# A change to a kernel

A Trainium2 kernel in raw Bass. Each change is traced through the code before it is run; then its result is given, and at the end why.

## The inputs

From the reference program:

~~~python
kernel_name = 'mk_vit_tower_cls_d1_tok_img256_r4_bac19c'
~~~

The reference program's inputs, by name, type and shape:

~~~text
x: float32 [8, 64, 128, 64]
cls_tok: float32 [1, 1, 64]
L0_tok_W: float32 [64, 1152]
L0_attn_WQ: float32 [64, 64]
L0_attn_WK: float32 [64, 64]
L0_attn_WV: float32 [64, 64]
L0_ffn_Wr: float32 [64, 8]
L0_ffn_br: float32 [8]
L0_ffn_W1: float32 [8, 64, 64]
L0_ffn_b1: float32 [8, 64]
L0_ffn_g1: float32 [8, 64]
L0_ffn_be1: float32 [8, 64]
L0_ffn_m1: float32 [8, 64]
L0_ffn_v1: float32 [8, 64]
L0_ffn_W2: float32 [8, 64, 64]
L0_ffn_b2: float32 [8, 64]
L0_ffn_g2: float32 [8, 64]
L0_ffn_be2: float32 [8, 64]
L0_ffn_m2: float32 [8, 64]
L0_ffn_v2: float32 [8, 64]
L0_ffn_Wo: float32 [8, 64, 64]
L0_ffn_bo: float32 [8, 64]
~~~

## The kernel

This version passes the check below. Parts that the changes do not touch are left out, as marked.

~~~python
from contextlib import ExitStack
import numpy as np
import concourse.bass as bass
from concourse import mybir
F32 = mybir.dt.float32
F32R = mybir.dt.float32r
ALU = mybir.AluOpType
ACT = mybir.ActivationFunctionType
AX = mybir.AxisListType.X
NB, C, T, V = 8, 64, 128, 64
D = 64
NTOK = 16
PATCH = 16
STEP = 8
S = V * NTOK
# ... lines 16 to 21 left out
CH = 512
# ... lines 23 to 36 left out
def tower(nc, x, cls_tok, tok_W, WQ, WK, WV, Wr, br, W1, b1, g1, be1, m1, v1,
          W2, b2, g2, be2, m2, v2, Wo, bo, ident_in, dft_in, out):
    ctx = ExitStack()
    def sb(name, shape, dt=F32):
        return ctx.enter_context(nc.sbuf_tensor(name, shape, dt))
    def pb(name, shape, dt=F32):
        return ctx.enter_context(nc.psum_tensor(name, shape, dt))
    def sem(name):
        return ctx.enter_context(nc.semaphore(name))
    with ctx:
        XW = sb("XW", [128, NPAIR * (S + 128)])
        X1 = sb("X1", [128, 4096])
        X = [x_[:, 0:4096].rearrange("p (j r v) -> p j r v", j=16, r=4) for x_ in (XW, X1)]
        WB = XW[:, 0:4096].rearrange("p (e s) -> p e s", e=NEXP)
        Z = sb("Z", [128, S])
        Zv = Z[:, 0:CH].rearrange("p (v n) -> p v n", n=NTOK)
# ... lines 53 to 61 left out
        facc = sb("facc", [128, 1, CH])
        eT = [sb(f"eT{i}", [128, CH]) for i in range(2)]
# ... lines 64 to 67 left out
        PT = [sb(f"PT{g}", [128, 4 * (g + 1), CH]) for g in range(2)]
        UT = sb("UT", [128, CH])
        U2 = [sb("U0", [128, CH]), UT]
        half_m = UT
        pv = sb("pv", [128, QG, D])
        ot = sb("ot", [128, QG, D])
        E2T = sb("E2T", [128, NB, CH])
# ... lines 75 to 84 stand in the diff
        WVT = sb("WVT", [128, D])
        e0B = sb("e0B", [128, D])
        c0B = sb("c0B", [128, D])
        c1B = sb("c1B", [128, D])
        e0T = sb("e0T", [64, 128])
# ... lines 90 to 129 left out
        dgs, s2B = Hs[:, 0:CH], Hs[:, CH:CH + NPAIR * D]
# ... lines 131 to 133 left out
        sumO = xc2[:, 0:5, :]
        wT = EPs[:, 0:CH]
        wTc = EPs[0:NEXP, CH:CH + 128]
        e2tok = e232[:, :, :].rearrange("p (i c) d -> p c i d", c=2)
        O32 = [xc, xc2]
        t2 = [[PT[1][:, e, :] for e in range(NEXP)],
              [(EPs[:, CH * e:CH * e + CH] if e < 4 else t2b[:, e - 4, :]) for e in range(NEXP)]]
        yT = [UT, Z[:, 0:CH]]
        Sp = [pb(f"Sp{i}", [128, 2 * CH]) for i in range(2)]
        PTp = [pb(f"PTp{i}", [128, CH]) for i in range(2)]
        MM = pb("MM", [128, 2 * CH])
        M0, M1 = MM[:, 0:CH], MM[:, CH:2 * CH]
        L1p = [[Sp[i][:, CH * c:CH * c + CH] for c in range(2)] for i in range(2)]
        L2p = [[PTp[0][:, :], PTp[1][:, :]], L1p[0]]
        yP = [[M0, M1], L1p[1]]
        Q0, Q1 = L1p[1]
        ld_first, ld_w0, ld_w, ld_ffn, ld_bn, st_cls = (
            sem(n) for n in "ld_first ld_w0 ld_w ld_ffn ld_bn st_cls".split())
        ld_x = [sem(f"ld_x{q}") for q in range(2)]
        ld_xa = [sem(f"ld_xa{q}") for q in range(2)]
        eye2_done, turn_low, turn_high, turn_pad, wodd_ready, wevn_ready, odd_done = (
# ... lines 155 to 160 stand in the diff
            sem(n) for n in "e_done sr_ready sr_done r0_done".split())
        et_ready, et_done, g_ready, g0_done, g1_done = (
            sem(n) for n in "et_ready et_done g_ready g0_done g1_done".split())
        s_ready, negm_done, exp_done, tri_done, p_done, pt_ready, pt_done = (
            sem(n) for n in "s_ready negm_done exp_done tri_done p_done pt_ready pt_done".split())
        u_ready, u_done, o_ready, p0_arg, p0_exp, p0_done, tot_done, rinv_done = (
            sem(n) for n in "u_ready u_done o_ready p0_arg p0_exp p0_done tot_done rinv_done".split())
        left_done = sem("left_done")
        a0_done, ot_done, pv_done, pvs_done, h2_done = (
            sem(n) for n in "a0_done ot_done pv_done pvs_done h2_done".split())
        n2_sum, n2_mean, n2_cent, n2_sq, n2_ss, n2_var, n2_rstd = (
            sem(n) for n in "n2_sum n2_mean n2_cent n2_sq n2_ss n2_var n2_rstd".split())
        e2_done, facc_done, e2t_ready, e2t_done = (
            sem(n) for n in "e2_done facc_done e2t_ready e2t_done".split())
        passed_pool, passed_dve, passed_pe = (
            sem(n) for n in "passed_pool passed_dve passed_pe".split())
        l1_ready, h1_done, l2_ready, t_done = (
            sem(n) for n in "l1_ready h1_done l2_ready t_done".split())
        l3_ready, y_done, ysum_done, tr_ready, o_done, hw_done = (
            sem(n) for n in "l3_ready y_done ysum_done tr_ready o_done hw_done".split())
# ... lines 181 to 193 stand in the diff
            "pe_steps": """a_ready bn_T c_e0T bn_rows c_vec q_bo k_r0T q_bo t_u46 t_o46 t_u7 k_eT t_o7 c_l1 q_lf q_lg c_l2
                q_wT q_bc q_wb q_bc q_bc q_bc c_l3 c_tr""".split(),
        }
        pool_steps, act_steps, dve_steps, pe_steps = (sem(engine) for engine in once)
# ... lines 198 to 202 left out
        def at(value):
            return max(value, 0) if isinstance(value, int) else value
        def bc(ap, n):
            return ap.unsqueeze(2).to_broadcast([ap.shape[0], ap.shape[1], n])
        def bct(ap, n):
            return ap.unsqueeze(1).to_broadcast([ap.shape[0], n, ap.shape[1]])
        def Hb(b, t0=0, n=NT):
            return H[:, bass.ds(b, 1), t0 * D:(t0 + n) * D].rearrange("p a (t d) -> p (a t) d", d=D)
# ... lines 211 to 223 left out
        def _(sp):
            sp.dma_start(ident[:, :], ident_in).then_inc(ld_first, 16)
            for i in range(2):
                sp.dma_start(Wraw[64 * i:64 * i + 64, :, :],
                             tok_W[:, NF * C * i:NF * C * (i + 1)].rearrange("d (f c) -> d f c", c=C)).then_inc(ld_w0, 16)
            def load_first(b):
                src = x[b, :, :, :].rearrange("c (j h r) v -> c j h (r v)", h=2, r=4)
                for js, done in ((slice(0, 9), ld_xa[b]), (slice(9, 16), ld_x[b])):
                    for half in range(2):
                        sp.dma_start(X[b][64 * half:64 * half + 64, js, :, :].rearrange("p j r v -> p j (r v)"),
                                     src[:, js, half, :]).then_inc(done, 16)
            def load_x(b, q):
                sp.wait_ge(y_ready, at(b - 1))
                for half in range(2):
# ... lines 238 to 243 stand in the diff
                sp.dma_start(W1f[64 * half:64 * half + 64, :].rearrange("p (e h) -> p e h", e=NEXP),
                               W1.rearrange("e d h -> d e h")).then_inc(ld_ffn, 16)
            for half in range(2):
                sp.dma_start(W2f[64 * half:64 * half + 64, :, :],
                               W2.rearrange("(a s) h k -> s h a k", s=2)[half, :, :, :]).then_inc(ld_ffn, 16)
            sp.dma_start(Wof[0:64, :, :], Wo.rearrange("e h k -> h e k")).then_inc(ld_ffn, 16)
            for s in range(2):
                sp.dma_start(Wof[64:128, 1 - s:NEXP:2, :], Wo.rearrange("(a s) h k -> s h a k", s=2)[s, :, :, :]).then_inc(ld_ffn, 16)
            sp.wait_ge(pool_steps, nth("wr_z", 1))
            for c in range(2):
                sp.dma_start(WrB[64 * c:64 * c + 64, NEXP * c:NEXP * c + NEXP], Wr).then_inc(ld_ffn, 16)
            for c in range(2):
                sp.dma_start(bo2[NEXP * c:NEXP * c + NEXP, c, :], bo).then_inc(ld_ffn, 16)
            sp.dma_start(brB[:, :], br.rearrange("(a e) -> a e", a=1).to_broadcast([128, NEXP])).then_inc(ld_ffn, 16)
            with sp.Fori(1, NB // 2) as j:
                load_x(2 * j, 0)
                load_x(2 * j + 1, 1)
            def store(b, q):
                sp.wait_ge(o_done, at(b + 1))
                dst = out[bass.ds(b, 1), 1:1 + S, :].rearrange("a (t p) d -> p (a t) d", p=128)
                sp.dma_start(dst, O32[q][:, :, :]).then_inc(st_out[q], 16)
            sp.wait_ge(oc_done, 1)
            sp.dma_start(out[:, 0, :], Oc[:, :]).then_inc(st_cls, 16)
            with sp.Fori(0, NB // 2) as j:
                store(2 * j, 0)
                store(2 * j + 1, 1)
            sp.wait_ge(st_out[0], at(8 * NB))
            sp.wait_ge(st_out[1], at(8 * NB))
            sp.wait_ge(st_cls, 16)
        @block.gpsimd
        def _(pool):
            pool.memset(half_m[:, :], -0.5).then_inc(pool_steps, 1)
            pool.memset(onesf[:, :], 1.0).then_inc(pool_steps, 1)
# ... lines 277 to 282 stand in the diff
            pool.wait_ge(pool_steps, nth("bo_z", 1))
            pool.memset(WrB[:, :], 0.0).then_inc(pool_steps, 1)
            pool.memset(U2[0][:, 0:128], 0.0).then_inc(pool_steps, 1)
            pool.memset(facc[:, :, :], 0.0).then_inc(facc_done, 1)
            pool.wait_ge(ld_first, 32)
            pool.wait_ge(eye2_done, 1)
            pool.tensor_tensor(turn[:, 22:NANG, :], bct(eye2[:, :], NANG - 22), bc(dft[:, 22:NANG], D), ALU.mult).then_inc(turn_high, 1)
# ... lines 290 to 295 left out
            pool.wait_ge(pool_steps, nth("pick_made", 3))
            pool.wait_ge(dve_steps, nth("c_ss", 1))
            pool.tensor_scalar(st[:, 2, 0:1], st[:, 1, 0:1], 1.0 / D, EPS_LN, ALU.mult, ALU.add).then_inc(pool_steps, 1)
            pool.wait_ge(pool_steps, nth("c_var", 1))
            pool.wait_ge(pool_steps, nth("const_set", 1))
            pool.tensor_tensor(st[:, 3, 0:1], st[:, 2, 0:1], half_m[:, 0:1], ALU.pow).then_inc(pool_steps, 1)
            pool.wait_ge(act_steps, nth("bn_Tc", 1))
            pool.tensor_scalar(bn[:, 1, :, :], bn[:, 1, :, :], 1.0, EPS_BN, ALU.mult, ALU.add).then_inc(pool_steps, 1)
            pool.tensor_tensor(bn[:, 2, :, :], bn[:, 2, :, :], bn[:, 3, :, :], ALU.subtract).then_inc(pool_steps, 1)
            pool.wait_ge(pool_steps, nth("bn_var", 1))
            pool.tensor_tensor(bn[:, 1, :, :], bn[:, 1, :, :], half_m[:, 0:2 * NPAIR].rearrange("p (l a) -> p l a", l=2),
                               ALU.pow).then_inc(pool_steps, 1)
            pool.wait_ge(pool_steps, nth("bn_rstd", 1))
            pool.tensor_tensor(bn_s[:, :, :], bn[:, 1, :, :], bn[:, 0, :, :], ALU.mult).then_inc(pool_steps, 1)
            pool.wait_ge(pool_steps, nth("bn_scale", 1))
            pool.tensor_tensor(bn[:, 2, :, :], bn[:, 2, :, :], bn_s[:, :, :], ALU.mult).then_inc(pool_steps, 1)
            pool.wait_ge(pool_steps, nth("bn_ms", 1))
            pool.tensor_tensor(bn_c[:, :, :], bn[:, 2, :, :], bn[:, 4, :, :], ALU.add).then_inc(pool_steps, 1)
            pool.wait_ge(pool_steps, nth("bn_shift", 1))
# ... lines 315 to 318 left out
            def ln1_rstd(b):
                pool.wait_ge(n1_ss, at(b + 1))
                pool.sem_inc(passed_pool)
                pool.tensor_scalar(st[:, 2, :], st[:, 1, :], 1.0 / D, EPS_LN, ALU.mult, ALU.add).then_inc(n1_var, 1)
                pool.wait_ge(n1_var, at(b + 1))
                pool.sem_inc(passed_pool)
                pool.tensor_tensor(st[:, 3, :], st[:, 2, :], cst[:, 8:8 + NT], ALU.pow).then_inc(n1_rstd, 1)
            def tri(b, t):
                pool.wait_ge(exp_done, at(8 * b + t + 1))
                pool.sem_inc(passed_pool)
# ... lines 329 to 331 left out
            def add_rest(b, g):
                pool.wait_ge(a0_done, at(2 * b + g + 1))
                pool.sem_inc(passed_pool)
                pool.tensor_tensor(pv[:, :, :], bc(pz[:, 4, :], D), bct(v0B[:, :], QG), ALU.mult).then_inc(pv_done, 1)
                pool.wait_ge(pv_done, at(2 * b + g + 1))
                pool.sem_inc(passed_pool)
                hb = Hb(b, QG * g, QG)
                pool.tensor_tensor(hb, hb, pv[:, :, :], ALU.add).then_inc(pvs_done, 1)
                pool.wait_ge(ot_done, at(2 * b + g + 1))
                pool.sem_inc(passed_pool)
                pool.wait_ge(pvs_done, at(2 * b + g + 1))
                pool.sem_inc(passed_pool)
                pool.tensor_tensor(hb, hb, ot[:, :, :], ALU.add).then_inc(h2_done, 1)
            def ln2_rstd(b):
                pool.wait_ge(n2_ss, at(b + 1))
                pool.sem_inc(passed_pool)
                pool.tensor_scalar(st2[:, 2, :], st2[:, 1, :], 1.0 / D, EPS_LN, ALU.mult, ALU.add).then_inc(n2_var, 1)
                pool.wait_ge(n2_var, at(b + 1))
                pool.sem_inc(passed_pool)
                pool.tensor_tensor(st2[:, 3, :], st2[:, 2, :], cst[:, 8:8 + NT], ALU.pow).then_inc(n2_rstd, 1)
            def feat_sum(b):
                pool.wait_ge(e2t_done, at(b + 1))
                pool.sem_inc(passed_pool)
# ... lines 355 to 360 stand in the diff
            pool.wait_ge(ld_ffn, 16 * 12)
# ... lines 362 to 374 stand in the diff
                        if t == 5:
                            ln2_rstd(b - 1)
                        if t == 7 and not last:
                            feat_sum(b - 1)
                    if not last:
                        if t == 1 + late:
                            ln1_rstd(b + 1)
                    if t == 6 + late:
                        add_rest(b, 0)
                    if t == 4 and last:
                        class_h()
            def class_h():
# ... lines 387 to 389 left out
                pool.tensor_tensor(h2c[:, :], ccx[:, :], c0B[0:8, :], ALU.add).then_inc(pool_steps, 1)
            def class_rstd():
                pool.wait_ge(dve_steps, nth("k_ss", 1))
                pool.tensor_scalar(clsS[:, 10:11], clsS[:, 9:10], 1.0 / D, EPS_LN, ALU.mult, ALU.add).then_inc(pool_steps, 1)
# ... lines 394 to 403 stand in the diff
            pool.wait_ge(pv_done, 2 * NB)
            pool.tensor_tensor(last, last, pv[:, :, :], ALU.add).then_inc(pool_steps, 1)
            class_rstd()
            for name, half in (("A", slice(0, QG)), ("B", slice(QG, NT))):
                pool.wait_ge(dve_steps, nth("t_ss" + name, 1))
                pool.tensor_scalar(st2[:, 2, half], st2[:, 1, half], 1.0 / D, EPS_LN, ALU.mult, ALU.add).then_inc(pool_steps, 1)
                pool.wait_ge(pool_steps, nth("t_var" + name, 1))
                pool.tensor_tensor(st2[:, 3, half], st2[:, 2, half], cst[:, 8:8 + QG], ALU.pow).then_inc(pool_steps, 1)
            def resid(b, c):
                hb = Hb(b, QG * c, QG)
                pool.tensor_tensor(hb, hb, wob[:, QG * c:QG * c + QG, :], ALU.add).then_inc(hw_done, 1)
# ... lines 415 to 418 left out
            pool.tensor_tensor(h2c[:, :], h2c[:, :], wob[0:8, NT, :], ALU.add).then_inc(hw_done, 1)
            with pool.Fori(0, NB) as b:
# ... lines 421 to 423 left out
        def _(act):
            def copy(dst, src):
                return act.activation(dst, src, ACT.Copy)
# ... lines 427 to 433 left out
            copy(sumO[:, 0:4, :], Sp[0][:, 0:4 * D].rearrange("p (r d) -> p r d", d=D)).then_inc(odd_done, 1)
            copy(sumO[64:128, 4, :], Sp[0][64:128, 4 * D:5 * D]).then_inc(odd_done, 1)
            act.wait_ge(dve_steps, nth("c_cent", 1))
            act.activation(e0B[:, :], c1B[:, :], ACT.Square).then_inc(act_steps, 1)
            act.wait_ge(pe_steps, nth("a_ready", 1))
            for i in range(2):
                copy(A32[:, i, :], M1[:, 0:D]).then_inc(act_steps, 1)
            copy(AT32[:, :], M1[0:64, D:2 * D]).then_inc(act_steps, 1)
            copy(WVT[:, :], M1[:, 2 * D:3 * D]).then_inc(act_steps, 1)
            def z_copy(b):
# ... lines 444 to 449 stand in the diff
                    .then_inc(h_done, 1)
            def ln1_sq(b, q):
                act.wait_ge(n1_cent, at(b + 1))
                act.activation(sq[:, :, :], xc[:, :, :], ACT.Square).then_inc(n1_sq, 1)
            def et_copy(b, q):
                act.wait_ge(et_ready, at(b + 1))
                copy(eT[q][:, :], M1[:, :]).then_inc(et_done, 1)
# ... lines 457 to 461 left out
            def g_copy(b, q, first=False):
                act.wait_ge(g_ready, at(b + 1))
                if first:
                    copy(G[q][:, 0:CH], M1[:, :]).then_inc(g0_done, 1)
                copy(G[q][:, CH:S], PTp[0][:, :]).then_inc(g1_done, 1)
                if not first:
                    copy(G[q][:, 0:CH], M1[:, :]).then_inc(g0_done, 1)
# ... lines 469 to 485 left out
            def u_copy(b, g):
                act.wait_ge(u_ready, at(2 * b + g + 1))
                act.wait_ge(o_ready, at(2 * b + g - 1))
                if g == 0:
                    act.wait_ge(pool_steps, nth("u0_z", 1))
                    copy(U2[0][0:64, :], M1[0:64, :]).then_inc(u_done, 1)
                    copy(U2[0][64:128, 128:CH], M1[64:128, 128:CH]).then_inc(u_done, 1)
                else:
                    copy(U2[1][:, :], M1[:, :]).then_inc(u_done, 1)
# ... lines 495 to 501 left out
            def e2t_copy(b, bank):
                act.wait_ge(e2t_ready, at(b + 1))
                copy(E2T[:, bass.ds(b, 1), :], bank[:, :].unsqueeze(1)).then_inc(e2t_done, 1)
            def h1_first(p, c):
                act.wait_ge(l1_ready, 2 * p + c + 1)
                act.activation(h1[0][:, c, p, :], M0, ACT.Relu, bias=c1[:, p:p + 1], scale=s1[:, p:p + 1]).then_inc(h1_done, 1)
            z_copy(0)
            act.wait_ge(pe_steps, nth("bn_T", 1))
            copy(bn[:, :, :, :], M1[:, 320:360].rearrange("p (n l a) -> p n l a", n=5, l=2)).then_inc(act_steps, 1)
            h_copy(0)
            act.wait_ge(pe_steps, nth("c_e0T", 1))
            copy(e0T[:, :], M1[0:64, 3 * D:3 * D + 128]).then_inc(act_steps, 1)
            ln1_sq(0, 0)
            act.wait_ge(pe_steps, nth("bn_rows", 1))
            copy(s2B, Q0[:, 0:NPAIR * D]).then_inc(act_steps, 1)
# ... lines 517 to 520 left out
            for s, c2 in enumerate((Q0[0:64, 256:260], Q1[0:64, 256:260])):
                copy(c2sel[:, 25 * s + 8::50], c2).then_inc(act_steps, 1)
            et_copy(0, 0)
            g_copy(0, 0, first=True)
            act.wait_ge(pe_steps, nth("c_vec", 1))
            act.wait_ge(pool_steps, nth("ag_z", 1))
            for c in range(2):
                copy(agT[64 * c:64 * c + 64, 2 * c:2 * c + 2], Q0[64 * c:64 * c + 64, 384:386]).then_inc(act_steps, 1)
            copy(ag[:, :, :], Q0[:, 0:2 * D].rearrange("p (a d) -> p a d", a=2)).then_inc(act_steps, 1)
            copy(v0B[:, :], Q0[:, 2 * D:3 * D]).then_inc(act_steps, 1)
            sr_copy(0, 0)
            expo(0, 0, 0)
            z_copy(1)
            def body(b, q, first=False, last=False, y_next=True):
                late, end = 1 if first else 0, 1 if last else 0
                for t in range(NT):
                    if t > 0:
                        pt_copy(b, t - 1)
                    elif not first:
                        pt_copy(b - 1, NT - 1)
                    if t == 5 + late and not last:
                        sr_copy(b + 1, 1 - q)
                    if t == 3 + late and not last:
# ... lines 544 to 551 stand in the diff
                        expo(b + 1, 1 - q, 0)
                    if t == 7 and y_next:
                        h_copy(b + 2)
                    if t == 0 and first:
                        h_copy(1)
                    if t == late and not last:
                        ln1_sq(b + 1, 1 - q)
                    if not first:
# ... lines 560 to 562 left out
                        if t == 3 and not y_next:
# ... lines 564 to 566 left out
                        if t == 4 and not y_next:
# ... lines 568 to 571 left out
                        if t == 7 and last:
                            class_exp(b, 1)
                            e2t_copy(b - 1, M0)
# ... lines 575 to 601 left out
            def last_sq(name, half):
                act.wait_ge(dve_steps, nth("t_cent" + name, 1))
                act.activation(sq[:, half, :], xc2[:, half, :], ACT.Square).then_inc(act_steps, 1)
            act.wait_ge(pe_steps, nth("t_u46", 1))
            act.wait_ge(o_ready, 2 * NB - 2)
            copy(UT[:, 0:3 * 128], M1[:, 0:3 * 128]).then_inc(act_steps, 1)
# ... lines 608 to 610 left out
            copy(UT[:, 3 * 128:CH], M0[:, 0:128]).then_inc(act_steps, 1)
            h1_half(0, 3, 0)
            act.wait_ge(pe_steps, nth("k_eT", 1))
            copy(e2cT[:, :], PTp[0][0:64, 128:136]).then_inc(act_steps, 1)
            copy(f64[:, :], PTp[0][0:64, 144:272]).then_inc(act_steps, 1)
# ... lines 616 to 625 left out
            copy(wT[:, 0:256], M0[:, 0:256]).then_inc(act_steps, 1)
            copy(wTc[:, :], M0[0:NEXP, 256:384]).then_inc(act_steps, 1)
            for i in range(NPAIR):
                act.wait_ge(pe_steps, nth("q_bc", i + 1))
                copy(WB[:, 2 * i:2 * i + 2, :], Sp[i % 2][:, :].rearrange("p (e s) -> p e s", e=2)).then_inc(act_steps, 1)
            def y_copy(b):
                act.wait_ge(l3_ready, at(4 * b + 4))
                act.wait_ge(tr_ready, at(b - 1))
                copy(yT[b % 2][:, :], Q0 if b == NB - 1 else M1).then_inc(y_done, 1)
            act.wait_ge(pe_steps, nth("c_l3", 1))
            copy(yTc[:, :], M1[0:64, 128:136]).then_inc(act_steps, 1)
# ... lines 637 to 644 left out
        def _(dve):
            dve.wait_ge(ld_first, 32)
            dve.tensor_tensor(eye2[:, :], ident[:, 0:D], ident[:, D:2 * D], ALU.add).then_inc(eye2_done, 1)
            dve.wait_ge(eye2_done, 1)
            dve.tensor_tensor(turn[:, 0:22, :], bct(eye2[:, :], 22), bc(dft[:, 0:22], D), ALU.mult).then_inc(turn_low, 1)
            dve.tensor_tensor(turn[:, NANG:NANG + 5, :], bct(eye2[:, :], 5), bc(dft[:, NANG:NANG + 5], D),
# ... lines 651 to 653 left out
            dve.wait_ge(dve_steps, nth("c_sum", 1))
            dve.tensor_scalar(st[:, 0, 0:1], st[:, 0, 0:1], -1.0 / D, None, ALU.mult).then_inc(dve_steps, 1)
            dve.wait_ge(dve_steps, nth("c_mean", 1))
            dve.tensor_scalar(c1B[:, :], c0B[:, :], st[:, 0, 0:1], None, ALU.add).then_inc(dve_steps, 1)
            dve.wait_ge(wevn_ready, 1)
            dve.wait_ge(odd_done, 2)
            sumE = Sp[0][:, CH:CH + 5 * D].rearrange("p (r d) -> p r d", d=D)
# ... lines 661 to 666 stand in the diff
            dve.tensor_scalar(e0B[:, :], c1B[:, :], st[:, 3, 0:1], None, ALU.mult).then_inc(dve_steps, 1)
            def ln1_centre(b):
                dve.wait_ge(h_done, at(b + 1))
                dve.sem_inc(passed_dve)
# ... lines 671 to 674 left out
                dve.tensor_tensor(xc[:, :, :], Hb(b), bc(st[:, 0, :], D), ALU.add).then_inc(n1_cent, 1)
# ... lines 676 to 685 left out
            def ln1_sr(b, q):
                dve.wait_ge(sr_done, at(b + 1))
                dve.tensor_reduce(r0min[:, bass.ds(b, 1)], sr[q][:, :, 1], AX, ALU.min).then_inc(r0_done, 1)
# ... lines 689 to 701 left out
            def class_arg(b, q, g):
                ts = slice(QG * g, QG * g + QG)
                dve.wait_ge(negm_done, at(8 * b + 4 * g + 4))
                dve.scalar_tensor_tensor(out=pz[:, 0, :], in0=sr[q][:, g:NT:2, 0], scalar=-1.0, in1=negm[q][:, ts],
                                         op0=ALU.mult, op1=ALU.add).then_inc(p0_arg, 1)
            def p0_rest(b, q, g):
# ... lines 708 to 713 left out
                dve.scalar_tensor_tensor(out=pz[:, 3, :], in0=rsum[q][:, ts], scalar=EPS_SUM, in1=pz[:, 2, :],
                                         op0=ALU.add, op1=ALU.add).then_inc(tot_done, 1)
# ... lines 716 to 725 left out
            def ln2_centre(b):
                dve.wait_ge(h2_done, at(2 * b + 2))
                dve.sem_inc(passed_dve)
# ... lines 729 to 732 left out
                dve.tensor_tensor(xc2[:, :, :], Hb(b), bc(st2[:, 0, :], D), ALU.add).then_inc(n2_cent, 1)
            def ln2_ss(b):
                dve.wait_ge(n2_sq, at(b + 1))
                dve.reduce_sum(st2[:, 1, :], e232[:, :, :], AX).then_inc(n2_ss, 1)
            def ln2_e(b):
                dve.wait_ge(n2_rstd, at(b + 1))
# ... lines 739 to 744 stand in the diff
            ln1_sr(0, 0)
            smax(0, 0, 0)
            def class_max():
                dve.wait_ge(pe_steps, nth("k_r0T", 1))
                dve.tensor_reduce(clsS[:, 0:1], M0[0:8, 0:128], AX, ALU.min).then_inc(dve_steps, 1)
# ... lines 750 to 752 left out
                dve.scalar_tensor_tensor(out=clsS[:, 2:3], in0=w00[0:8, 0:1], scalar=SCALE, in1=clsS[:, 1:2],
                                         op0=ALU.mult, op1=ALU.add).then_inc(dve_steps, 1)
            def class_weight():
# ... lines 756 to 759 left out
                dve.tensor_scalar(clsS[:, 5:6], clsS[:, 4:5], EPS_SUM, None, ALU.add).then_inc(dve_steps, 1)
# ... lines 761 to 764 left out
            def class_centre():
# ... lines 766 to 770 left out
                dve.tensor_scalar(ccx[:, :], h2c[:, :], clsS[:, 8:9], None, ALU.add).then_inc(dve_steps, 1)
# ... lines 772 to 774 left out
            def body(b, q, first=False, last=False, y_next=True):
                late, end = 1 if first else 0, 1 if last else 0
                for t in range(NT):
                    if t < NT - 1:
# ... lines 779 to 785 stand in the diff
                        if t == late:
                            ln1_centre(b + 1)
                        if t == 1 + late:
                            ln1_ss(b + 1, 1 - q)
                        if t == 2 + late:
# ... lines 791 to 793 left out
                    if not first:
# ... lines 795 to 808 left out
                    if t == 6 and not y_next:
                        dve.wait_ge(pe_steps, nth("q_bo", 1 + end))
                        dve.tensor_tensor(bo2[0:2 * NEXP, end, :], M1[0:2 * NEXP, 4 * D:5 * D], bo2[0:2 * NEXP, end, :],
                                          ALU.add).then_inc(dve_steps, 1)
# ... lines 813 to 828 left out
            dve.wait_ge(dve_steps, nth("c_e0", 1))
            dve.tensor_tensor(c1B[:, :], e0B[:, :], ag[:, 1, :], ALU.mult).then_inc(dve_steps, 1)
            dve.wait_ge(dve_steps, nth("c_w00p", 1))
# ... lines 832 to 950 left out
        def _(pe):
# ... lines 952 to 971 left out
            fold(CH, (0, 2, 4, 6, 8))
            fold_pad(CH, (0,)).then_inc(wevn_ready, 1)
            def y_part(b, n, j0):
# ... lines 975 to 977 left out
                if n == 0 and j0 == 8:
                    pe.wait_ge(ld_x[b], 32)
                for c in range(2):
                    vs = slice(32 * c, 32 * c + 32)
                    rows = slice(64 * c, 64 * c + 64)
                    if n < 4:
                        pe.matmul(M0[rows, 32 * j0:32 * j0 + 256], Wef[:, n, 0, :], X[b][:, j0:j0 + 8, n, vs],
                                  start=(n == 0), stop=False, skip_group_check=True)
                    else:
                        j1 = min(j0 + 9, 16)
                        pe.matmul(M0[rows, 32 * j0:32 * (j1 - 1)], Wef[:, n - 4, 1, :], X[b][:, j0 + 1:j1, n - 4, vs],
                                  start=False, stop=(n == 7 and j0 == 0), skip_group_check=True)
                if n == 7 and j0 == 8:
                    y_pad(b).then_inc(y_ready, 1)
            def y_pad(q):
                for c in range(2):
# ... lines 994 to 1013 stand in the diff
                    ins = pe.transpose(M0[:, 128 * i:128 * i + 128], Z[:, 128 * i:128 * i + 128], ident[:, :])
                ins.then_inc(zt_ready, 1)
            def e_turn(b, q):
                pe.wait_ge(e_done, at(b + 1))
# ... lines 1018 to 1021 left out
            def g_pair(b, q, late=0):
                pe.wait_ge(et_done, at(b + 1))
                pe.wait_ge(pt_done, at(NCH * (b - 1) + 3 + 2 * late))
# ... lines 1025 to 1028 left out
            def sr_turn(b, q, late=0):
                pe.wait_ge(pt_done, at(NCH * (b - 1) + 4 + 2 * late))
# ... lines 1031 to 1033 left out
            def score(b, q, t):
# ... lines 1035 to 1039 left out
                pe.sem_inc(passed_pe)
# ... lines 1041 to 1060 left out
            def u_last(first, last, bank, c0):
                for k in range(QG + last + 1):
                    lo, hi = 128 * max(first, k - QG), 128 * last + 128
                    top = D if k % 4 in (1, 2) else 0
                    ins = pe.matmul(bank[top:top + D, c0 + lo - 128 * first:c0 + hi - 128 * first], e32[1][:, place(k), :],
                                    PT[1][:, k, lo:hi], start=(k < 2), stop=(k in ((4, 6) if last == 2 else (6, 7))),
                                    skip_group_check=True)
                ins.then_inc(pe_steps, 1)
            def u_group(b, q, g, lo=0, hi=None):
# ... lines 1070 to 1078 left out
                for k in range(lo, hi):
                    q0 = 128 * max(0, k - QG * g)
                    top = D if k % 4 in (1, 2) else 0
                    half = slice(top, top + D)
# ... lines 1083 to 1151 left out
            def layer1_first(p, c):
# ... lines 1153 to 1161 left out
                for s in range(2):
                    ins = pe.matmul(M0[64 * s:64 * s + 64, :], W1f[rows, 128 * p + 64 * s:128 * p + 64 * s + 64], E2T[rows, 0, :], **ON)
                ins.then_inc(l1_ready, 1)
            def body(b, q, first=False, last=False, y_next=True):
                late, end = 1 if first else 0, 1 if last else 0
                for t in range(NT):
                    if t < NT - 2:
                        score(b, q, t + 2)
                    if t == 0 and first:
                        z_turn(1)
                    if not last:
                        if t == 3 + late:
                            e_turn(b + 1, 1 - q)
                        if t == 4 + late:
                            sr_turn(b + 1, 1 - q, late)
                        if t >= NT - 2:
                            score(b + 1, 1 - q, t - (NT - 2))
# ... lines 1179 to 1185 stand in the diff
                            u_group(b - 1, 1 - q, 1, 0, QG if last else 2 * QG)
                        if t == 1 + end:
                            o_group(b - 1, 1)
# ... lines 1189 to 1196 stand in the diff
                        g_pair(b + 1, 1 - q, late)
                    if t == 4 + late:
                        u_group(b, q, 0)
                    if t == 7 and not first and not last:
                        pe.wait_ge(ot_done, at(2 * b + 1))
                        if not y_next:
                            pe.wait_ge(dve_steps, nth("bn_bo", 1))
                        e2_turn(b - 1, M1)
                    if t in (2, 3) and not y_next:
                        layer1_first(end, t - 2)
                    if t == 5 and not y_next:
# ... lines 1208 to 1210 left out
                    if t == 6 and last:
                        pe.wait_ge(h1_done, 6)
                        e2_turn(b - 1, M0)
# ... lines 1214 to 1217 left out
                    if t == 1 and last:
                        pe.wait_ge(r0_done, at(NB))
                        pe.wait_ge(h1_done, 2)
                        pe.transpose(M0[0:8, 0:128], r0min[:, :], ident[:, :]).then_inc(pe_steps, 1)
            body(0, 0, first=True)
            with pe.Fori(0, NB // 2 - 2) as j:
# ... lines 1224 to 1246 left out
            def layer2(b, p):
# ... lines 1248 to 1258 left out
                for c in range(2):
                    for s in range(2):
                        rows = slice(64 * s, 64 * s + 64)
                        half = 64 * (1 - s if c else s)
# ... lines 1263 to 1361 left out
            for e in range(NEXP):
                ins = pe.matmul(M1[0:64, 128:136], Wof[0:64, e, :], t2c[:, e, :], start=(e == 0), stop=(e == NEXP - 1),
                                skip_group_check=True)
# ... lines 1365 to 1414 left out
~~~

## The check

Each version is built for the chip and then run in the instruction-level simulator with its race detector on. The run must end, and the outputs must be finite and agree with the reference within bounds. A version can fail by a data race, a semaphore race, a deadlock, NaN or inf, wrong values, a read of memory that it has not written, or a refusal by the build. The simulator fills memory that was never written with NaN and refuses most reads of bytes that still belong to an earlier tile.

## Change 1, to the kernel above

~~~diff
--- before.py
+++ after.py
@@ -75,10 +75,15 @@
         h1 = [h_.rearrange("p (c a s) -> p c a s", c=2, a=NPAIR)
               for h_ in (sb("h1", [128, 2 * NPAIR * CH])[:, :], X1[:, :])]
         t2b = sb("t2b", [128, NPAIR, CH])
+        XS = h1[0].rearrange("p c a s -> p (c a s)")[:, 0:2048].rearrange("p (m r v) -> p m r v", m=8, r=4)
         ident = sb("ident", [128, 128])
         dft = sb("dft", [128, NANG + len(PADF)])
         eye2 = sb("eye2", [128, D])
         Wef = sb("Wef", [128, 5, 2, D])
+        W2E = sb("W2E", [128, 4, D])
+        XP = [sb(f"XP{q}", [128, V]) for q in range(2)]
+        Z1 = sb("Z1", [128, CH // 2])
+        Z1v = Z1[:, :].rearrange("p (m v) -> p v m", m=8)
         A32 = sb("A32", [128, 2, D])
         AT32 = sb("AT32", [64, D])
         qkv = sb("qkv", [64, 3, D])
@@ -155,6 +160,8 @@
             sem(n) for n in "eye2_done turn_low turn_high turn_pad wodd_ready wevn_ready odd_done".split())
         y_ready, z_done, zt_ready, h_done = (
             sem(n) for n in "y_ready z_done zt_ready h_done".split())
+        yo_ready, ye_ready, z1_done, zo_done, xs_done = (
+            sem(n) for n in "yo_ready ye_ready z1_done zo_done xs_done".split())
         n1_sum, n1_mean, n1_cent, n1_sq, n1_ss, n1_var, n1_rstd = (
             sem(n) for n in "n1_sum n1_mean n1_cent n1_sq n1_ss n1_var n1_rstd".split())
         e_done, sr_ready, sr_done, r0_done = (
@@ -181,13 +188,13 @@
         oc_done = sem("oc_done")
         st_out = [sem(f"st_out{i}") for i in range(2)]
         once = {
-            "pool_steps": """const_set const_set const_set const_set ag_z gwp_z bo_z wr_z u0_z pick_made pick_made pick_made c_var c_rstd bn_var bn_m bn_rstd bn_scale bn_ms bn_shift
+            "pool_steps": """const_set const_set const_set const_set wef_z ag_z gwp_z bo_z wr_z u0_z pick_made pick_made pick_made c_var c_rstd bn_var bn_m bn_rstd bn_scale bn_ms bn_shift
                 bn_c2z bn_diag bn_w2
                 k_h1 k_h2 t_pvs k_var k_rstd t_varA t_rstdA t_varB t_rstdB c_t""".split(),
             "act_steps": """c_sq a_copied a_copied a_copied a_copied bn_Tc c_e0Tc
                 bn_row bn_neg bn_neg bn_neg bn_neg bn_c2 bn_c2 c_ag c_ag c_vecc c_vecc
                 k_exp k_sq t_u46c t_sqA t_u7c k_eTc q_cmc t_sqB q_exp q_wTa q_wTc q_bcc q_bcc q_bcc q_bcc c_y""".split(),
-            "dve_steps": """c_sum c_mean c_cent wef_done wef_done wef_done c_ss c_e0 c_w00p c_w00
+            "dve_steps": """c_sum c_mean c_cent wef_done wef_done wef_done wef2_done wef2_done c_ss c_e0 c_w00p c_w00
                 bn_bo k_max k_max2 k_neg k_p0 k_tot k_rc k_a0 k_sum k_mean k_cent bn_bo k_ss
                 t_sumA t_meanA t_centA t_h46 t_h46 t_h46 t_ssA k_e2 t_h7 t_meanB t_centB t_ssB t_e c_hs c_ha c_h1
                 q_lga q_lgb q_mx q_sub c_m c_m q_sum q_rc q_w q_w q_wc q_wTd q_wbc""".split(),
@@ -238,6 +245,9 @@
                     src = x[bass.ds(b, 1), :, :, :].rearrange("a c (j h r) v -> (a c) j h (r v)", h=2, r=4)
                     sp.dma_start(X[q][64 * half:64 * half + 64, :, :, :].rearrange("p j r v -> p j (r v)"),
                                  src[:, :, half, :]).then_inc(ld_x[q], 16)
+                for half in range(2):
+                    edge = x[bass.ds(b, 1), :, T - 1, :].rearrange("a c v -> (a c) v")
+                    sp.dma_start(XP[q][64 * half:64 * half + 64, :], edge).then_inc(ld_x[q], 16)
             load_first(0)
             load_first(1)
             for half in range(2):
@@ -277,6 +287,7 @@
             pool.memset(cst[:, :], 1.0 / NB).then_inc(pool_steps, 1)
             pool.wait_ge(pool_steps, nth("const_set", 3))
             pool.memset(cst[:, 8:16], -0.5).then_inc(pool_steps, 1)
+            pool.memset(Wef[0:64, 4, 0, :], 0.0).then_inc(pool_steps, 1)
             pool.memset(agT[:, :], 0.0).then_inc(pool_steps, 1)
             pool.memset(gwp[:, :, :, :], 0.0).then_inc(pool_steps, 1)
             pool.memset(bo2[:, :, :], 0.0).then_inc(pool_steps, 1)
@@ -355,6 +366,14 @@
                 pool.wait_ge(facc_done, at(b + 1))
                 pool.sem_inc(passed_pool)
                 pool.tensor_tensor(facc[:, :, :], facc[:, :, :], E2T[:, bass.ds(b, 1), :], ALU.add).then_inc(facc_done, 1)
+            def x_sum(b, q, m):
+                if m == 0:
+                    pool.wait_ge(ld_x[q], at(32 * b + 32 - 32 * q))
+                    pool.sem_inc(passed_pool)
+                    pool.wait_ge(y_ready, at(b))
+                    pool.sem_inc(passed_pool)
+                other = X[q][:, 2 * m + 2, :, :] if m < 7 else bct(XP[q][:, :], 4)
+                pool.tensor_tensor(XS[:, m, :, :], X[q][:, 2 * m + 1, :, :], other, ALU.add).then_inc(xs_done, 1)
             pool.wait_ge(pool_steps, nth("const_set", 4))
             ln1_rstd(0)
             tri(0, 0)
@@ -362,13 +381,17 @@
             pool.wait_ge(act_steps, nth("bn_row", 1))
             pool.tensor_tensor(W2f[:, :, :], W2f[:, :, :], s2B.rearrange("p (a n) -> p a n", a=NPAIR),
                                ALU.mult).then_inc(pool_steps, 1)
-            def body(b, q, first=False, last=False):
+            def body(b, q, first=False, last=False, y_next=True):
                 late, end = 1 if first else 0, 1 if last else 0
                 for t in range(NT):
                     if t < NT - 1:
                         tri(b, t + 1)
                     elif not last:
                         tri(b + 1, 0)
+                    if y_next:
+                        for m in ((), (), (), (0, 1, 2), (3, 4, 5, 6, 7))[t] if first and t < 5 else () if first or t > 4 else \
+                                ((0, 1), (2, 3), (4, 5), (6,), (7,))[t]:
+                            x_sum(b + 2, q, m)
                     if not first:
                         if t == 2 + end:
                             add_rest(b - 1, 1)
@@ -394,10 +417,12 @@
                 pool.wait_ge(pool_steps, nth("k_var", 1))
                 pool.tensor_tensor(clsS[:, 11:12], clsS[:, 10:11], cst[0:8, 8:9], ALU.pow).then_inc(pool_steps, 1)
             body(0, 0, first=True)
-            with pool.Fori(0, NB // 2 - 1) as j:
+            with pool.Fori(0, NB // 2 - 2) as j:
                 body(2 * j + 1, 1)
                 body(2 * j + 2, 0)
-            body(NB - 1, 1, last=True)
+            body(NB - 3, 1)
+            body(NB - 2, 0, y_next=False)
+            body(NB - 1, 1, last=True, y_next=False)
             last = Hb(NB - 1, QG, QG)
             pool.wait_ge(a0_done, 2 * NB)
             pool.tensor_tensor(pv[:, :, :], bc(pz[:, 4, :], D), bct(v0B[:, :], QG), ALU.mult).then_inc(pv_done, 1)
@@ -444,6 +469,10 @@
                 act.wait_ge(y_ready, at(b + 1))
                 act.wait_ge(zt_ready, at(b))
                 copy(Zv, M0[:, :].rearrange("p (n v) -> p v n", n=NTOK)).then_inc(z_done, 1)
+            def z1_copy(b):
+                act.wait_ge(yo_ready, at(b - 1))
+                act.wait_ge(z_done, at(b))
+                copy(Z1[:, :], M0[:, 0:256]).then_inc(z1_done, 1)
             def h_copy(b):
                 act.wait_ge(zt_ready, at(b + 1))
                 copy(Hb(b).rearrange("p (c i) d -> p c i d", c=2), M0[:, :].rearrange("p (i c d) -> p c i d", c=2, d=D))\
@@ -544,8 +573,8 @@
                         et_copy(b + 1, 1 - q)
                     if t == 4 + late and not last:
                         g_copy(b + 1, 1 - q)
-                    if t == 7 and y_next:
-                        z_copy(b + 2)
+                    if t == (3 if first else 2) and y_next:
+                        z1_copy(b + 2)
                     if t < NT - 1:
                         expo(b, q, t + 1)
                     elif not last:
@@ -661,6 +690,9 @@
             dve.tensor_tensor(Wef[:, 0:4, 0, :], sumE[:, 0:4, :], sumO[:, 0:4, :], ALU.add).then_inc(dve_steps, 1)
             dve.tensor_tensor(Wef[:, 0:4, 1, :], sumE[:, 0:4, :], sumO[:, 0:4, :], ALU.subtract).then_inc(dve_steps, 1)
             dve.tensor_tensor(Wef[64:128, 4, 1, :], sumE[64:128, 4, :], sumO[64:128, 4, :], ALU.subtract).then_inc(dve_steps, 1)
+            dve.tensor_scalar(W2E[:, :, :], sumE[:, 0:4, :], 2.0, None, ALU.mult).then_inc(dve_steps, 1)
+            dve.scalar_tensor_tensor(out=Wef[64:128, 4, 0, :], in0=sumE[64:128, 4, :], scalar=-1.0, in1=sumO[64:128, 4, :],
+                                     op0=ALU.mult, op1=ALU.subtract).then_inc(dve_steps, 1)
             dve.wait_ge(act_steps, nth("c_sq", 1))
             dve.reduce_sum(st[:, 1, 0:1], e0B[:, :], AX).then_inc(dve_steps, 1)
             dve.wait_ge(pool_steps, nth("c_rstd", 1))
@@ -739,6 +771,17 @@
                 dve.tensor_tensor(e2tok, xc2[:, :, :].rearrange("p (c i) d -> p c i d", c=2),
                                   st2[:, 3, :].rearrange("p (c i) -> p c i", c=2).unsqueeze(3).to_broadcast([128, 2, QG, D]),
                                   ALU.mult).then_inc(e2_done, 1)
+            def z_even(b):
+                dve.wait_ge(ye_ready, at(b - 1))
+                dve.wait_ge(z1_done, at(b - 1))
+                dve.wait_ge(zt_ready, at(b))
+                dve.tensor_tensor(Zv[:, :, 0:NTOK:2], M0[:, 256:CH].rearrange("p (m v) -> p v m", m=8), Z1v, ALU.add).then_inc(zo_done, 1)
+            def z_odd(b):
+                dve.wait_ge(y_ready, at(b + 1))
+                dve.tensor_tensor(Zv[:, :, 1:NTOK:2], M0[:, 0:256].rearrange("p (m v) -> p v m", m=8), Z1v, ALU.subtract).then_inc(zo_done, 1)
+                dve.wait_ge(zo_done, at(2 * b - 2))
+                dve.tensor_tensor(Zv[:, :, 1:NTOK - 1:2], Zv[:, :, 1:NTOK - 1:2],
+                                  M0[:, 288:CH].rearrange("p (m v) -> p v m", m=7), ALU.subtract).then_inc(z_done, 1)
             ln1_centre(0)
             ln1_ss(0, 0)
             ln1_e(0, 0)
@@ -779,7 +822,11 @@
                         smax(b, q, t + 1)
                     if t == 6 and last:
                         class_arg(b, q, 1)
+                    if t == 7 and y_next:
+                        z_odd(b + 2)
                     mask(b, q, t)
+                    if t == 5 and y_next:
+                        z_even(b + 2)
                     if t == NT - 1 and not last:
                         smax(b + 1, 1 - q, 0)
                     if not last:
@@ -994,20 +1041,30 @@
                     ins = pe.matmul(M0[64 * c:64 * c + 64, CH - 32:CH], Wef[64:128, 4, 1, :], X[q][64:128, 15, 3, 32 * c:32 * c + 32],
                                     start=False, stop=True, skip_group_check=True)
                 return ins
-            def y_piece(b, q, n):
+            def y_half(b, q, n):
+                k, i = divmod(n, 4)
                 if n == 0:
-                    pe.wait_ge(ld_x[q], at(16 * b + 32 - 16 * q))
+                    pe.wait_ge(ld_x[q], at(32 * b + 32 - 32 * q))
                     pe.wait_ge(h_done, at(b))
+                if n == 8:
+                    pe.wait_ge(z1_done, at(b - 1))
+                    pe.wait_ge(xs_done, at(8 * (b - 1)))
+                c0 = (0, 256, 0)[k]
+                weights = (Wef[:, i, 1, :], Wef[:, i, 0, :], W2E[:, i, :])[k]
                 for c in range(2):
                     vs = slice(32 * c, 32 * c + 32)
-                    if n < 4:
-                        pe.matmul(M0[64 * c:64 * c + 64, :], Wef[:, n, 0, :], X[q][:, :, n, vs],
-                                  start=(n == 0), stop=False, skip_group_check=True)
-                    else:
-                        pe.matmul(M0[64 * c:64 * c + 64, 0:CH - 32], Wef[:, n - 4, 1, :], X[q][:, 1:16, n - 4, vs],
-                                  start=False, stop=False, skip_group_check=True)
+                    blocks = (X[q][:, 1:16:2, i, vs], X[q][:, 0:16:2, i, vs], XS[:, :, i, vs])[k]
+                    ins = pe.matmul(M0[64 * c:64 * c + 64, c0:c0 + 256], weights, blocks,
+                                    start=(i == 0), stop=(i == 3 and k < 2), skip_group_check=True)
+                if n == 3:
+                    ins.then_inc(yo_ready, 1)
                 if n == 7:
-                    y_pad(q).then_inc(y_ready, 1)
+                    ins.then_inc(ye_ready, 1)
+                if n == 11:
+                    for c in range(2):
+                        ins = pe.matmul(M0[64 * c:64 * c + 64, 224:256], Wef[:, 4, 0, :], X[q][:, 15, 3, 32 * c:32 * c + 32],
+                                        start=False, stop=True, skip_group_check=True)
+                    ins.then_inc(y_ready, 1)
             def z_turn(b):
                 pe.wait_ge(z_done, at(b + 1))
                 for i in range(QG):
@@ -1179,7 +1236,8 @@
                     if t == 1 and last:
                         u_group(b - 1, 1 - q, 1, QG)
                     if t == 0 and y_next and not first:
-                        y_piece(b + 2, q, 0)
+                        y_half(b + 2, q, 0)
+                        y_half(b + 2, q, 1)
                     p_turn(b, t, late)
                     if not first:
                         if t == 0:
@@ -1189,8 +1247,9 @@
                     if t == 5 + late:
                         o_group(b, 0)
                     if y_next:
-                        for n in ((), (0, 1) if first else (1,), (2, 3), (4,), (5,), (6,), (7,), ())[t]:
-                            y_piece(b + 2, q, n)
+                        for n in ((), (), (0, 1, 2, 3), (4, 5, 6), (7,), (8, 9), (10, 11), ())[t] if first else \
+                                ((), (2, 3), (4, 5, 6), (7,), (), (8, 9), (10, 11), ())[t]:
+                            y_half(b + 2, q, n)
                         if t == 7:
                             z_turn(b + 2)
                     if t == 3 + late and not last:
~~~

### Trace

1. Hunks in order.
- SBUF: `XS` aliases the first 2048 floats per partition of `h1[0]`; new `W2E` [128,4,64], `XP[0..1]` [128,64], `Z1` [128,256].
- New semaphores `yo_ready ye_ready z1_done zo_done xs_done`.
- Step lists: `wef_z` follows the four `const_set`; two `wef2_done` follow three `wef_done`.
- `load_x`: two more DMAs into `XP[q]` on `ld_x[q]`.
- Pool: memset `Wef[0:64, 4, 0, :]`; `x_sum` writes `XS`; body gains `y_next`, loop shortened.
- ACT: `z1_copy` (M0[:, 0:256] to `Z1`) replaces the in-loop `z_copy`.
- DVE: writes `W2E` and `Wef[64:128, 4, 0, :]`; `z_even` at t=5, `z_odd` at t=7.
- PE: `y_half` replaces `y_piece`, twelve pieces into halves of M0.

2. Step lists. The `wef_z` memset follows the fourth `const_set` memset and precedes `agT`; the two DVE instructions follow the three `Wef` writes. Positions match the lists, so `nth` stays aligned. No printed line waits on `wef_z` or `wef2_done`. DVE side: `wef2_done` precedes `ln1_e(0, 0)` on a strict-FIFO queue, and PE's `e_turn` waits `e_done`, all before `y_half(2)`. Pool side: `y_half` n=8 waits `xs_done`, raised later on Pool than the memset; the readers sit at n=8..11. `sumE` and `sumO` reads stand behind `wevn_ready` and `odd_done`. New SBUF is 1024+512+1024 = 2560 bytes per partition; the total cannot be formed from the printed lines.

3. `ld_x` counts. `load_first` gives 32; each `load_x` gives 64. b=2,q=0: 32·2+32 = 96 = 32+64. b=3,q=1: 96+32−32 = 96. b=4: 160; b=7: 224+0 = 224 = 32+3·64. Each wait is the full total. Can the next load fill the count early? `load_x(4, 0)` waits `y_ready` ≥ 3, raised at n=11 of b=2, after PE's wait and after Pool's (via `xs_done` ≥ 8). The same wait covers the overwrite of `X[q]` and `XP[q]`: Pool's eight reads complete before n=8.

4. `XS`. Pool writes for b after `y_ready` ≥ b, meaning PE finished n=11 of b−1, the last `XS` reader. PE waits `xs_done` ≥ 8(b−1): 8 for b=2, 48 for b=7; eight increments per b, first body (0,1,2),(3..7). Alias with `h1[0]`: `h1_first` waits `l1_ready`, raised by `layer1_first` in body 6, after n=11 of b=7 in body 5 in PE order. Closed by that chain.

5. Pool loop: bodies 0, 1–4, 5, then 6 and 7 with `y_next=False`; `x_sum` runs for b=2..7. PE's loop has the same bound `NB // 2 - 2`; the remaining calls on PE, ACT and DVE are left out.

6. Remaining counts. `yo_ready`, `ye_ready`, `z1_done` start at b=2 with 1, and waits are b−1. `zo_done`: two per b, wait 2b−2: 2 for b=2, 12 for b=7. `z_done`: 1, 2 from `z_copy(0)`, `z_copy(1)`, then 3 from `z_odd(2)`; `z_turn(2)` waits 3. `z1_copy(b)` waits `z_done` ≥ b, the end of `z_odd(b−1)`, last reader of `Z1`. `z_even` waits `zt_ready` ≥ b, so `z_turn(b−1)` has read `Z`. Counts agree.

7. M0, one bank, per b. The Trainium skill, "PSUM — Partial Sum Buffer", states that two engines on one bank and quadrant at once collide, whether or not the columns are disjoint, and that guarding goes by bank.
- n=0..3 write M0[:, 0:256] after `h_done` ≥ b; `yo_ready` at n=3.
- ACT `z1_copy` reads M0[:, 0:256], all four quadrants, after `yo_ready`.
- n=4..7 write M0[:, 256:512], all four quadrants. `y_half` has waits only at n==0 and n==8.
Is n=4 held behind `z1_done`? First body: n=0..3 at t=2, n=4,5,6 at t=3, `z1_copy` at ACT t=3. Other bodies: n=3 at t=1, n=4,5,6 at t=2, `z1_copy` at ACT t=2. In ACT's trip the order is `pt_copy(b, t−1)`, `z1_copy`, `expo(b, q, t+1)`. Before n=4, PE runs `score(b, t+2)` and `p_turn(b, t)`. `p_turn(b, t)` depends on `expo(b, t)`, issued in ACT's trip t−1, before `z1_copy`; `pt_copy(b, t−1)` also precedes it. `score(b, t+2)` reuses the `Sp` of tile t, freed by `smax(b, t)`. The bodies of those helpers are left out, but every ACT increment they could need without deadlock logic precedes `z1_copy`. So PE's writes at n=4..6 are unordered with ACT's read of the same bank, at disjoint columns, in the very same trip t.

8. Second pair. `z_even` at DVE t=5 reads M0[:, 256:512] after `ye_ready` and `z1_done`. PE n=8,9 at t=5 write M0[:, 0:256] after `z1_done` and `xs_done` only; nothing on PE waits on `zo_done`. PE's `p_turn(b, 5)` needs `mask(b, 5)`, which DVE issues just before `z_even`. So `z_even` and n=8,9 start together on the M0 bank, again unordered at disjoint columns. `z_odd` waits `y_ready` ≥ b+1 and `z_turn` waits `z_done`, so those accesses are ordered.

9. Written-bits. `start=(i == 0)` is set for both c, on different quadrants. n=4's start clears the bank's bits but leaves the data at 0:256 for ACT. n=8's start clears bits again and leaves 256:512 for `z_even` and `z_odd`. The n=11 pad matmul on 224:256 accumulates onto bits set by n=8..11. No group is broken.

10. Values. Call A=`Wef[:, i, 0]`=E+O, B=`Wef[:, i, 1]`=E−O. Old token n = A·X[n] + B·X[n+1]. `Z1`[m] = B·X[2m+1]; upper half P[m] = A·X[2m]; even token = P+`Z1`, matching. Odd: 2E·(X[2m+1]+X[2m+2]) − B·X[2m+1] − A·X[2m+2] = A·X[2m+1] + B·X[2m+2], matching for m<7. For m=7: 2E·(X15+XP) − B·X15 − (E4+O4)·xlast = A·X15 + (2ΣE − E4 − O4)·xlast. The old pad term is (E4−O4)·xlast, so ΣE over the four slots and both halves must equal E4. The folds that define E4 are left out; the form fits an edge-replicated pad where E4 sums both block halves. `XP` holds t = T−1 on both partition halves; rows 0:64 of `Wef[:, 4, 0]` are zero.

11. Legality. Each DVE op has one PSUM input; `scalar_tensor_tensor` reads PSUM `sumE` and SBUF `sumO`, both from partition 64. Pool touches SBUF only. Matmul outputs are at most 256 columns inside one bank. `z_odd`'s third op waits `zo_done` for its same-engine read.

12. Deadlock. `z_even` at DVE t=5 needs n=7 (PE t=3 or 4), earlier. `z_odd` at t=7 needs n=11 at PE t=6, which needs `mask(b, 6)` at most, and Pool's sums by t=4. `z1_copy` needs n=3 from PE's previous trip. No cycle appears.

13. Weighing. Counts, aliases, bits and values hold on the printed lines. Two places leave PE writes and an ACT or DVE read unordered on the M0 bank: n=4..6 against `z1_copy`, first met for b=2 in body 0, and n=8,9 against `z_even`. Both are placed in the same trip, so no incidental chain orders them. The bytes are disjoint, so a detector tracking bytes only would let the run pass, but the check counts a bank conflict as a race. The forecast is a PSUM bank conflict at n=4 against `z1_copy`.

Verdict before the run: it fails with a data race (chance of passing: 42 in 100).

### Result

The version failed with a data race.

~~~text
PsumBankConflict: PSUM bank conflict (core 0): Activation READ(MM) and the earlier PE WRITE(MM) both use PSUM bank 6, partitions 0-31, and nothing orders them: the earlier instruction is PE instruction #175 and engine Activation is only synchronized with PE instructions through #162.
Prior Instruction I-3152 :  PE Matmult out=[dt.float32@MM_set+256:[[1024, 64], [1, 256]]] in=[dt.float32@XW_set+128:[[4608, 128], [512, 8], [1, 32]], dt.float32@Wef_set+256:[[640, 128], [1, 64]]] start_tensor_calc=False stop_tensor_calc=False tile_size=(128, 64) tile_position=(0, 0) 
Current Instruction I-848 : ACT Activation wait:S[z_done]>=2 out=[dt.float32@Z1_set:[[256, 128], [1, 256]]] in=[dt.float32@MM_set:[[1024, 128], [1, 256]], 0, 1, 0] func=ActivationFunctionType.Copy  update:S[z1_done]++1
~~~

## Trying a fix

Step 7: the PE write at `MM_set+256` is piece n=4 for b=2, and the Activation read is `z1_copy(2)`; both use bank 6. PE must await `z1_done` before n=4. Step 8's `z_even` pair likewise needs `zo_done` at n=8, with count 2b-3.

~~~diff
--- before.py
+++ after.py
@@ -1047,6 +1047,8 @@
                     pe.wait_ge(ld_x[q], at(32 * b + 32 - 32 * q))
                     pe.wait_ge(h_done, at(b))
+                if n == 4:
+                    pe.wait_ge(z1_done, at(b - 1))
                 if n == 8:
-                    pe.wait_ge(z1_done, at(b - 1))
+                    pe.wait_ge(zo_done, at(2 * b - 3))
                     pe.wait_ge(xs_done, at(8 * (b - 1)))
                 c0 = (0, 256, 0)[k]
~~~

PE now writes the upper half only after `z1_copy` has read the bank, and rewrites the lower half only after `z_even`. The new `zo_done` wait is 1 for b=2 and 11 for b=7, and `z_odd` raises the count only after `y_ready`. DVE reaches `z_even` right after `mask(b, 5)`, so no cycle shows on printed lines. Left-out helper waits, and values that the first fault hid, remain the risk. Chance of passing: 84 in 100.

The patched version passed the check.

The pass confirms that the two waits order PE with `z1_copy` and `z_even`; the patched version was not run on a chip. The cause's "piece n=4" is false: `Wef_set+256` at 128 elements per slot is `Wef[:, 2, 0, :]`, so n=6, which the wait at n=4 also covers. The patch cures the fault and gives up the same-bank overlap. The `zo_done` wait was not tested alone.

## Why change 1 failed

The rule is in the Trainium skill, "PSUM — Partial Sum Buffer": two engines on one bank and quadrant collide even at disjoint columns. In the passing kernel `z_copy` read M0 only after `y_ready`, once all pieces were written. In the change `z1_copy` reads after `yo_ready`, which n=3 raises, while PE goes on to n=4..6 with no wait for `z1_done`. On a chip, an overlap raises `PSUM_COLLISION` and can corrupt the read.

The trace in hindsight. Step 7 decided it: it named `z1_copy` against the unordered writes n=4..6 in the M0 bank. Step 13 named n=4 of that group, where the message shows n=6. Step 11 miscounts: `z_odd` issues two DVE operations, and it is the second that waits on `zo_done`. The result settles step 13's doubt: the check tracks banks, not only bytes. The patched version also guards step 8's pair. Step 7 leaned on the left-out bodies of `score` and `p_turn`, step 5 on left-out body calls, step 10 on the left-out folds behind E4. The patched version keeps that arithmetic, which settles step 10 for the simulator.

To carry over. When a change splits one PSUM bank into column halves so that ScalarE or VectorE reads one half while TensorE fills the other, check that each matmul writing that bank and quadrant is ordered before or after every such read, by a direct wait or through a chain of waits. Disjoint columns in the same bank and quadrant do not separate the accesses.
